# A change to a kernel

A Trainium2 kernel in raw Bass. Each change is traced through the code before it is run; then its result is given, and at the end why.

## The inputs

From the reference program:

~~~python
kernel_name = 'mk_adj_resnorm_d1_adj_r2_b74223'
_drawn_inputs = setup_inputs
def setup_inputs(seed: int=0):
    np.random.seed(seed)
    _w = jnp.asarray
    def _rec_inputs():
        import jax
        import jax.numpy as jnp
        _gk = jax.random.key(seed)
        x = -0.000125 + 0.9999 * jax.random.normal(jax.random.fold_in(_gk, 1), (16, 512, 512), jnp.float32)
        _a = jax.random.bernoulli(jax.random.fold_in(_gk, 2), 0.0078125, (16, 512, 512))
        _a = jnp.logical_or(_a, jnp.swapaxes(_a, -1, -2))
        _a = jnp.logical_or(_a, jnp.eye(512, dtype=bool))
        _af = _a.astype(jnp.float32)
        _af = _af * jax.random.uniform(jax.random.fold_in(_gk, 3), (16, 512, 512), jnp.float32, 0.05, 0.999994)
        adj = _af
        return (x, adj)
    x, adj = _rec_inputs()
    def _L0_gnn_setup():
        import jax, jax.numpy as jnp
        import numpy as np
        B, N, H, E = (64, 256, 512, 4)
        BN_EPS = 1e-05
        key = jax.random.key(seed)
        ks = jax.random.split(key, 6)
        x = jax.random.normal(ks[0], (B, N, H), dtype=jnp.float32)
        adj = jax.random.uniform(ks[1], (B, N, N), dtype=jnp.float32)
        stdv = 1.0 / np.sqrt(H)
        expert_w = jax.random.uniform(ks[2], (E, H, H), minval=-stdv, maxval=stdv, dtype=jnp.float32)
        r_std = 1.0 / np.sqrt(H)
        router_w = jax.random.uniform(ks[3], (H, E), minval=-r_std, maxval=r_std, dtype=jnp.float32)
        router_b = jax.random.uniform(ks[4], (E,), minval=-r_std, maxval=r_std, dtype=jnp.float32)
        bn_gamma = jnp.ones((E, H), dtype=jnp.float32)
        bn_beta = jnp.zeros((E, H), dtype=jnp.float32)
        return {'x': x, 'adj': adj, 'router_w': router_w, 'router_b': router_b, 'expert_w': expert_w, 'bn_gamma': bn_gamma, 'bn_beta': bn_beta}
    _L0_gnn_all = _L0_gnn_setup()
    _L0_gnn_in = {k: v for k, v in _L0_gnn_all.items() if k in ('router_w', 'router_b', 'expert_w', 'bn_gamma', 'bn_beta')}
    del _L0_gnn_all
    return {'x': x, 'adj': adj, 'L0_gnn_router_w': _L0_gnn_in['router_w'], 'L0_gnn_router_b': _L0_gnn_in['router_b'], 'L0_gnn_expert_w': _L0_gnn_in['expert_w'], 'L0_gnn_bn_gamma': _L0_gnn_in['bn_gamma'], 'L0_gnn_bn_beta': _L0_gnn_in['bn_beta']}
def setup_inputs(seed=0):
    import zlib
    import numpy as np
    out = dict(_drawn_inputs(seed))
    spreads = {'L0_gnn_bn_gamma': (1.0, 0.2), 'L0_gnn_bn_beta': (0.0, 0.1)}
    factors = {}
    for name, (base, spread) in spreads.items():
        noise = np.random.default_rng([zlib.crc32(name.encode()), seed]).standard_normal(out[name].shape)
        drawn = base * np.exp(spread * noise) if base else spread * noise
        out[name] = jnp.asarray(drawn.astype(out[name].dtype))
    for name, factor in factors.items():
        out[name] = (out[name] * factor).astype(out[name].dtype)
    return out
~~~

## The kernel

This version passes the check below. Lines that stand in the diff are not repeated here, as marked.

~~~python
from contextlib import ExitStack
import concourse.bass as bass
from concourse import mybir
P = 128
F32 = mybir.dt.float32
F32R = mybir.dt.float32r
I32 = mybir.dt.int32
ALU = mybir.AluOpType
ACT = mybir.ActivationFunctionType
AX_X = mybir.AxisListType.X
def build(nc, x, adj_t, w, router_wt, router_b, gamma, beta, out):
    B, N, H = x.shape
    E = w.shape[0]
    C = H // P
    SLOT = C * N
    LOADS = 4
    X0, OUT0, T0 = 0, 6, 6 + B
    SLOTS = T0 + 2
    BN_EPS = LN_EPS = 1e-5
    assert N == H == C * P
    x_by4 = x.rearrange("b (p c) h -> b p (c h)", c=C)
    adj_by4 = adj_t.rearrange("b (p c) n -> b p (c n)", c=C)
    w_v = w.rearrange("e (c p) k -> e p c k", p=P)
    x_rows = x.rearrange("b (c p) h -> b p c h", p=P)
    out_rows = out.rearrange("b (c p) h -> b p c h", p=P)
    with ExitStack() as ctx:
        def sb(name, shape, dt=F32):
            return ctx.enter_context(nc.sbuf_tensor(name, shape, dt))
        def sem(name):
            return ctx.enter_context(nc.semaphore(name))
        arena = sb("arena", [P, SLOTS * SLOT])
        base = nc.lookup_mloc("arena").addr
        def split_part(name, slot):
            return nc.alloc_sbuf_tensor_at(name, [P, C, N], F32R, offset=base + slot * SLOT * 4)
        xhi, xlo = split_part("xhi", 0), split_part("xlo", 1)
# ... lines 36 to 46 stand in the diff
        xsum = sb("xsum", [P, H])
        junk = sb("junk", [P, H])
        racc = sb("router_partial", [P, E])
        ones = sb("ones", [P, P])
        ident = sb("ident", [P, P])
        scores = sb("scores", [P, E])
        best = sb("best", [P, 1])
        rank = sb("rank", [P, E])
        high = sb("high", [P, 1])
        down = sb("down", [P, E])
        top1 = sb("top1", [P, B], I32)
        top1f = sb("top1f", [P, B])
        iota = sb("iota", [P, E])
        mask = sb("mask", [P, E, B])
        cnt = sb("cnt", [P, E])
        rcnt = sb("rcnt", [P, E])
        st6 = sb("bn_parts", [P, C, 6])
        half_sq = sb("half_sq", [P, C, 2])
        half_sum = sb("half_sum", [P, C, 2])
        mv = sb("sums_of_batch", [P, B, 2, C])
        tot = sb("expert_sums", [P, E, 2, C])
        avg = sb("expert_means", [P, E, 2, C])
        var = sb("expert_var", [P, E, C])
        std = sb("expert_std", [P, E, C])
# ... lines 71 to 88 stand in the diff
        xlo_done, alo_done, wlo_done, tlo_done = sem("xlo_done"), sem("alo_done"), sem("wlo_done"), sem("tlo_done")
        xsum_step, xsum_done, racc_done = sem("xsum_step"), sem("xsum_done"), sem("racc_done")
        scores_done, scores_read = sem("scores_done"), sem("scores_read")
        best_done, rank_done, high_done, top1_done = sem("best_done"), sem("rank_done"), sem("high_done"), sem("top1_done")
        t_full = sem("t_full")
        t_used = sem("t_used")
        o_full = sem("o_full")
        o_kept = sem("o_kept")
        bn_done, half_step, mv_done = sem("bn_done"), sem("half_step"), sem("mv_done")
        coef_step = sem("coef_step")
        var_done, std_done = sem("var_done"), sem("std_done")
        coef_done = sem("coef_done")
        loaded_row = [sem(f"loaded_row{q}") for q in range(LOADS)]
        aff_v, aff_a = sem("aff_v"), sem("aff_a")
# ... lines 103 to 140 stand in the diff
                    j = j0 + q
# ... lines 142 to 192 stand in the diff
                    act.wait_ge(t_used, (C - 1) * (i - 1) + c + 1)
                elif not first:
                    act.wait_ge(o_full, C * i)
                nc.scalar.activation(thi[:, c, :], t_bank[c][:, :], ACT.Copy).then_inc(thi_done, 1)
            def keep(i):
                for c in range(C):
                    act.wait_ge(o_full, C * i + c + 1)
                    nc.scalar.activation(slot(OUT0 + i, c), o_bank[c][:, :], ACT.Copy).then_inc(o_kept, 1)
            def step(i, keeps=True, w=True, following=True, first=False):
                if keeps:
                    keep(i - 2)
                if w:
                    w_hi(i - 1, first=isinstance(i, int) and i == 1)
                if following:
                    x_hi(i + 1)
                t_hi(i, 0, first)
                if following:
# ... lines 210 to 224 stand in the diff
            def affine(j, q, first=False):
                if not first:
                    act.wait_ge(turned, C * (j - 1))
                for c in range(AFF_DVE, C):
# ... lines 229 to 234 stand in the diff
                    nc.scalar.activation(squares[c], slot(X0 + j, c), ACT.Square, bias=nm[q][:, c:c + 1],
                                         accum_out=ssq[q][:, c:c + 1]).then_inc(sq_done, 1)
                act.wait_ge(sq_done, C * (j + 1))
                if not (isinstance(j, int) and j < 2):
                    act.wait_ge(rs_done, j - 1)
                nc.scalar.activation(sd[q][:, :], ssq[q][:, :], ACT.Sqrt, bias=eps[:, 0:1],
                                     scale=1.0 / H).then_inc(sd_done, 1)
            act.wait_ge(coef_done, 1)
            affine(0, 0, first=True)
# ... lines 244 to 257 stand in the diff
            nc.vector.memset(eps[:, :], BN_EPS).then_inc(const_set, 1)
# ... lines 259 to 275 stand in the diff
                                        ALU.subtract).then_inc(tlo_done, 1)
            def route(i, first=False):
                if first:
                    dve.wait_ge(loaded_const, 64)
                else:
                    dve.wait_ge(scores_done, i)
                dve.wait_ge(xsum_done, i + 1)
                for e in range(E):
                    if e or not first:
# ... lines 285 to 297 stand in the diff
                dve.wait_ge(best_done, i + 1)
                nc.vector.scalar_tensor_tensor(rank[:, :], scores[:, :], best[:, 0:1], down[:, :], ALU.is_ge,
                                               ALU.mult).then_inc(rank_done, 1)
                dve.wait_ge(rank_done, i + 1)
                nc.vector.tensor_reduce(high[:, :], rank[:, :], AX_X, ALU.max).then_inc(high_done, 1)
                dve.wait_ge(high_done, i + 1)
                nc.vector.tensor_scalar(top1[:, bass.ds(i, 1)], high[:, :], -1.0, float(E), ALU.mult,
                                        ALU.add).then_inc(top1_done, 1)
            def bn(i, first=False):
                for c in range(C):
                    dve.wait_ge(o_kept, C * i + c + 1)
                    if not first and not c:
                        dve.wait_ge(mv_done, 2 * i)
                    nc.vector.bn_stats(st6[:, c, :], slot(OUT0 + i, c)).then_inc(bn_done, 1)
                m, v = (st6[:, :, :].rearrange("p c (h s) -> p c h s", h=2)[:, :, :, t] for t in (1, 2))
                dve.wait_ge(bn_done, C * (i + 1))
                nc.vector.tensor_tensor(half_sq[:, :, :], m, m, ALU.mult).then_inc(half_step, 1)
                nc.vector.tensor_tensor(mv[:, bass.ds(i, 1), 0].rearrange("p b c -> p (b c)"), m[:, :, 0], m[:, :, 1],
                                        ALU.add).then_inc(mv_done, 1)
                dve.wait_ge(half_step, 2 * i + 1)
                nc.vector.scalar_tensor_tensor(half_sum[:, :, :], half_sq[:, :, :], N / 2, v, ALU.mult,
                                               ALU.add).then_inc(half_step, 1)
# ... lines 320 to 331 stand in the diff
                if following:
                    a_lo(i + 1)
                t_lo(i, 1)
                t_lo(i, 2)
# ... lines 336 to 374 stand in the diff
            dve.wait_ge(std_done, 1)
            link(nc.vector.reciprocal(std[:, :, :], std[:, :, :]))
            link(nc.vector.tensor_tensor(ab[:, :, 0], std[:, :, :], gb[:, 0], ALU.mult))
            link(nc.vector.tensor_tensor(ab[:, :, 1], mean_e, ab[:, :, 0], ALU.mult))
            link(nc.vector.tensor_tensor(ab[:, :, 1], gb[:, 1], ab[:, :, 1], ALU.subtract))
            by_batch = prod.rearrange("p (s b e) -> p s b e", s=2 * C, b=B)
            link(nc.vector.tensor_tensor(
                by_batch,
                ab[:, :, :, :].rearrange("p e s c -> p (s c) e").unsqueeze(2).broadcast_to([P, 2 * C, B, E]),
                mask[:, :, :].rearrange("p e b -> p b e").unsqueeze(1).broadcast_to([P, 2 * C, B, E]), ALU.mult))
            nc.vector.tensor_reduce(abb[:, :, :, :].rearrange("p s c b -> p (s c) b"), by_batch, AX_X,
                                    ALU.add).then_inc(coef_done, 1)
            dve.wait_ge(coef_done, 1)
            def affine(j, q, first=False):
                if not first:
                    dve.wait_ge(turned, C * (j - 1))
                for c in range(AFF_DVE):
                    nc.vector.tensor_scalar(slot(T0 + q, c), slot(OUT0 + j, c), abb[:, 0, c, bass.ds(j, 1)],
                                            abb[:, 1, c, bass.ds(j, 1)], ALU.mult, ALU.add).then_inc(aff_v, 1)
            def rows(j, q, l):
                dve.wait_ge(loaded_row[l], (j - l) * (16 // LOADS) + 16)
                for c in range(C):
                    dve.wait_ge(turned, C * j + c + 1)
                    nc.vector.scalar_tensor_tensor(slot(X0 + j, c), bank[C * q + c][:, :], 0.0, slot(X0 + j, c), ALU.max,
# ... lines 399 to 411 stand in the diff
            affine(1, 1, first=True)
            rows(0, 0, 0)
            affine(2, 0)
            rows(1, 1, 1)
            final(0, 0)
            with dve.Fori(2, B - 5, 4) as j0:
                for u in range(4):
                    j, q = j0 + u, u % 2
                    affine(j + 1, 1 - q)
                    rows(j, q, (2 + u) % LOADS)
                    final(j - 1, 1 - q)
            affine(B - 1, 1)
            rows(B - 2, 0, (B - 2) % LOADS)
            final(B - 3, 1)
            rows(B - 1, 1, (B - 1) % LOADS)
            final(B - 2, 0)
            final(B - 1, 1)
        @block.tensor
        def _(pe):
            def product(dst, parts, start, stop):
                (shi, slo), (mhi, mlo) = parts
# ... lines 433 to 452 stand in the diff
                        mm = product(t_bank[h][:, :], ((xhi[:, m, cols], xlo[:, m, cols]), (ahi[:, m, :], alo[:, m, :])),
# ... lines 454 to 463 stand in the diff
                        mm = product(o_bank[k][:, :], ((whi[:, h, cols], wlo[:, h, cols]), (thi[:, h, :], tlo[:, h, :])),
                                     h == 0, h == C - 1)
                        if h == C - 1:
# ... lines 467 to 479 stand in the diff
                for n in range(C):
                    if not first:
                        pe.wait_ge(summed, C * (j - 2) + n + 1)
                    for k in range(C):
                        mm = nc.tensor.transpose(bank[C * q + n][:, k * P:(k + 1) * P],
                                                 arena[:, (T0 + q) * SLOT + k * N + n * P:][:, 0:P], ident[:, :])
                    mm.then_inc(turned, 1)
            pe.wait_ge(ident_set, 2)
            pe.wait_ge(o_kept, C * B)
            turn(0, 0, first=True)
            turn(1, 1, first=True)
            with pe.Fori(2, B - 1, 2) as j0:
                for q in range(2):
                    turn(j0 + q, q)
def kernel(x, adj, L0_gnn_router_w, L0_gnn_router_b, L0_gnn_expert_w, L0_gnn_bn_gamma, L0_gnn_bn_beta):
    import numpy as np
    import concourse.bacc as bacc
    from concourse import mybir as mb
    from concourse.bass_utils import run_bass_kernel_spmd
    E, H = L0_gnn_bn_gamma.shape
    layout = {
        "x": np.ascontiguousarray(x),
        "adj_t": np.ascontiguousarray(np.swapaxes(adj, 1, 2)),
        "w": np.ascontiguousarray(L0_gnn_expert_w),
        "router_wt": np.ascontiguousarray(np.transpose(L0_gnn_router_w)).reshape(-1),
        "router_b": np.ascontiguousarray(L0_gnn_router_b),
        "gamma": np.ascontiguousarray(np.transpose(np.reshape(L0_gnn_bn_gamma, (E, H // 128, 128)), (2, 0, 1))),
        "beta": np.ascontiguousarray(np.transpose(np.reshape(L0_gnn_bn_beta, (E, H // 128, 128)), (2, 0, 1))),
    }
    nc = bacc.Bacc("TRN2", target_bir_lowering=False, num_devices=1)
    aps = [nc.dram_tensor(f"{k}_dram", v.shape, mb.dt.float32, kind="ExternalInput").ap() for k, v in layout.items()]
    out = nc.dram_tensor("out_dram", layout["x"].shape, mb.dt.float32, kind="ExternalOutput").ap()
    build(nc, *aps, out)
    r = run_bass_kernel_spmd(nc, [{f"{k}_dram": v for k, v in layout.items()}], core_ids=[0])
    return r.results[0]["out_dram"]
~~~

## The check

Each version is built for the chip and then run in the instruction-level simulator with its race detector on. The run must end, and the outputs must be finite and agree with the reference within bounds. A version can fail by a data race, a semaphore race, a deadlock, NaN or inf, wrong values, a read of memory that it has not written, or a refusal by the build. The simulator fills memory that was never written with NaN and refuses most reads of bytes that still belong to an earlier tile.

## Change 1, to the kernel above

~~~diff
--- before.py
+++ after.py
@@ -36,11 +36,15 @@
         ahi, alo = split_part("ahi", 2), split_part("alo", 3)
         whi, wlo = split_part("whi", 4), split_part("wlo", 5)
         thi, tlo = split_part("thi", T0), split_part("tlo", T0 + 1)
+        xhi0, xlo0 = split_part("xhi0", OUT0), split_part("xlo0", OUT0 + 1)
+        ahi0, alo0 = split_part("ahi0", OUT0 + 2), split_part("alo0", OUT0 + 3)
+        whi_last, wlo_last = split_part("whi_last", 2), split_part("wlo_last", 3)
         def slot(s, c=None, n=1):
             if c is None:
                 return arena[:, bass.ds(s * SLOT, SLOT)]
             return arena[:, bass.ds(s * SLOT + c * N, n * N)]
-        x_stage, a_stage, w_stage = OUT0 + B - 2, OUT0 + B - 1, 5
+        by_chunk = arena[:, :].rearrange("p (s n) -> p s n", n=N)
+        x_stage, a_stage, w_stage, w_stage_last = OUT0 + B - 2, OUT0 + B - 1, 5, 3
         rw = sb("router_w_rows", [P, E, H])
         rb = sb("router_b_rows", [P, E])
         gb = sb("gamma_beta", [P, 2, E, C])
@@ -71,18 +75,20 @@
         ab = sb("scale_shift", [P, E, 2, C])
         abb = sb("scale_shift_of_batch", [P, 2, C, B])
         eps = sb("eps", [P, 1])
-        s1 = [sb(f"rowsum{q}", [P, C]) for q in range(2)]
-        nm = [sb(f"negmean{q}", [P, C]) for q in range(2)]
-        ssq = [sb(f"rowsq{q}", [P, C]) for q in range(2)]
-        sd = [sb(f"rowstd{q}", [P, C]) for q in range(2)]
-        rs = [sb(f"rowrstd{q}", [P, C]) for q in range(2)]
+        row_stats = sb("row_stats", [P, 6, 2, C])
+        s1, nm, ssq, sd, rs, nmr = ([row_stats[:, t, q] for q in range(2)] for t in range(6))
+        weight = xsum[:, 0:2 * E * B].rearrange("p (s e b) -> p s e b", s=2, e=E)
+        last_share = xsum[:, 2 * E * B:2 * E * (B + C)].rearrange("p (s e c) -> p s e c", s=2, e=E)
         prod = rw[:, 0, :]
         squares = [junk[:, :]] + [rw[:, e, :] for e in range(1, C)]
         bank = [ctx.enter_context(nc.psum_tensor(f"bank{i}", [P, 512], F32)) for i in range(8)]
         t_bank, o_bank = bank[:4], bank[4:]
         scores_ps = t_bank[C - 1]
         loaded_const = sem("loaded_const")
-        loaded_x, loaded_a, loaded_w = sem("loaded_x"), sem("loaded_a"), sem("loaded_w")
+        loaded_xc = [sem(f"loaded_x_chunk{c}") for c in range(C)]
+        loaded_ac = [sem(f"loaded_a_chunk{c}") for c in range(C)]
+        loaded_x, loaded_a = sem("loaded_x"), sem("loaded_a")
+        loaded_w, loaded_w_last = sem("loaded_w"), sem("loaded_w_last")
         const_set = sem("const_set")
         ident_set = sem("ident_set")
         xhi_done, ahi_done, whi_done, thi_done = sem("xhi_done"), sem("ahi_done"), sem("whi_done"), sem("thi_done")
@@ -103,38 +109,52 @@
         turned = sem("turned")
         summed = sem("summed")
         nm_done, sq_done, sd_done, rs_done = sem("nm_done"), sem("sq_done"), sem("sd_done"), sem("rs_done")
-        fin_done = sem("fin_done")
+        nmr_done = sem("nmr_done")
+        fin_done, fin_a = sem("fin_done"), sem("fin_a")
         stored = sem("stored")
         AFF_DVE = 2
         AFF_ACT = C - AFF_DVE
+        FIN_DVE = 3
+        FIN_ACT = C - FIN_DVE
         block = ctx.enter_context(nc.Block())
         @block.sync
         def _(sp):
-            def load_xa(i, first=False):
-                if not first:
-                    sp.wait_ge(xlo_done, i)
-                    sp.wait_ge(xsum_done, i)
+            def load_chunks(i):
+                for c in range(C):
+                    if i:
+                        sp.wait_ge(xlo_done, C * (i - 1) + c + 1)
+                        sp.wait_ge(xsum_done, i)
+                    sp.dma_start(slot(x_stage, c), x_by4[i, :, c * H:(c + 1) * H]).then_inc(loaded_xc[c], 16)
+                    if i:
+                        sp.wait_ge(alo_done, C * (i - 1) + c + 1)
+                    sp.dma_start(slot(a_stage, c), adj_by4[i, :, c * N:(c + 1) * N]).then_inc(loaded_ac[c], 16)
+            def load_xa(i):
+                sp.wait_ge(xlo_done, C * i)
+                sp.wait_ge(xsum_done, i)
                 sp.dma_start(slot(x_stage), x_by4[bass.ds(i, 1)].rearrange("b p f -> (b p) f")).then_inc(loaded_x, 16)
-                if not first:
-                    sp.wait_ge(alo_done, i)
+                sp.wait_ge(alo_done, C * i)
                 sp.dma_start(slot(a_stage), adj_by4[bass.ds(i, 1)].rearrange("b p f -> (b p) f")).then_inc(loaded_a, 16)
-            load_xa(0, first=True)
+            load_chunks(0)
             sp.dma_start(rw[:, :, :].rearrange("p e h -> p (e h)"), router_wt.partition_broadcast(P)).then_inc(loaded_const, 16)
             sp.dma_start(rb[:, :], router_b.partition_broadcast(P)).then_inc(loaded_const, 16)
             sp.dma_start(gb[:, 0], gamma).then_inc(loaded_const, 16)
             sp.dma_start(gb[:, 1], beta).then_inc(loaded_const, 16)
-            load_xa(1)
+            load_chunks(1)
             with sp.Fori(2, B) as i:
                 load_xa(i)
             def load_rows(j, q):
                 sp.dma_start(slot(X0 + j).rearrange("p (c h) -> p c h", c=C),
                              x_rows[bass.ds(j, 1)].rearrange("b p c h -> (b p) c h")).then_inc(loaded_row[q], 16)
             def store_rows(j):
-                sp.wait_ge(fin_done, C * (j + 1))
+                sp.wait_ge(fin_done, FIN_DVE * (j + 1))
+                sp.wait_ge(fin_a, FIN_ACT * (j + 1))
                 sp.dma_start(out_rows[bass.ds(j, 1)].rearrange("b p c h -> (b p) c h"),
                              slot(X0 + j).rearrange("p (c h) -> p c h", c=C)).then_inc(stored, 16)
             sp.wait_ge(t_full, C * B)
-            for j in range(LOADS):
+            for j in range(2):
+                load_rows(j, j)
+            sp.wait_ge(o_full, C * B)
+            for j in range(2, LOADS):
                 load_rows(j, j)
             with sp.Fori(0, B - 2 * LOADS + 1, LOADS) as j0:
                 for q in range(LOADS):
@@ -142,51 +162,80 @@
                     sp.wait_ge(summed, C * (j + 1))
                     load_rows(j + LOADS, q)
                     store_rows(j)
-            for j in range(B - LOADS, B):
+            for j in range(B - LOADS, B - 1):
                 store_rows(j)
-            sp.wait_ge(stored, 16 * B)
+            for h in range(2):
+                sp.wait_ge(fin_done, FIN_DVE * (B - 1) + (C // 2 if h == 0 else FIN_DVE))
+                if h:
+                    sp.wait_ge(fin_a, FIN_ACT * B)
+                cs = slice(h * C // 2, (h + 1) * C // 2)
+                sp.dma_start(out_rows[B - 1, :, cs, :],
+                             slot(X0 + B - 1).rearrange("p (c h) -> p c h", c=C)[:, cs, :]).then_inc(stored, 16)
+            sp.wait_ge(stored, 16 * (B + 1))
         @block.gpsimd
         def _(pool):
             nc.gpsimd.memset(ident[:, :], 0.0).then_inc(ident_set, 1)
             pool.wait_ge(ident_set, 1)
             nc.gpsimd.affine_select(out=ident[:, :], in_=ident[:, :], compare_op=ALU.not_equal, fill=1.0, base=0,
                                     pattern=[[-1, P]], channel_multiplier=1).then_inc(ident_set, 1)
-            def load_w(i, first=False):
+            def load_w(i, first=False, last=False):
                 pool.wait_ge(top1_done, i + 1)
-                if not first:
+                if last:
+                    pool.wait_ge(t_full, C * B)
+                elif not first:
                     pool.wait_ge(o_full, C * i)
                 e = pool.value_load(top1[0:1, bass.ds(i, 1)], min_val=0, max_val=E - 1)
-                pool.dma_start(slot(w_stage).rearrange("p (c k) -> p c k", c=C),
-                             w_v[bass.ds(e, 1)].rearrange("e p c k -> (e p) c k")).then_inc(loaded_w, 16)
-            def sum_x(i, first=False):
-                pool.wait_ge(loaded_x, 16 * (i + 1))
-                if not first:
+                pool.dma_start(slot(w_stage_last if last else w_stage).rearrange("p (c k) -> p c k", c=C),
+                               w_v[bass.ds(e, 1)].rearrange("e p c k -> (e p) c k")).then_inc(loaded_w_last if last else loaded_w, 16)
+            def sum_x(i, chunks=False):
+                if chunks:
+                    pool.wait_ge(loaded_xc[0], 16 * (i + 1))
+                    pool.wait_ge(loaded_xc[1], 16 * (i + 1))
+                else:
+                    pool.wait_ge(loaded_x, 16 * (i - 1))
+                if not (chunks and i == 0):
                     pool.wait_ge(racc_done, E * i)
                 nc.gpsimd.tensor_tensor(xsum[:, :], slot(x_stage, 0), slot(x_stage, 1), ALU.add).then_inc(xsum_step, 1)
                 for c in range(2, C):
+                    if chunks:
+                        pool.wait_ge(loaded_xc[c], 16 * (i + 1))
                     pool.wait_ge(xsum_step, (C - 2) * i + c - 1)
                     nc.gpsimd.tensor_tensor(xsum[:, :], xsum[:, :], slot(x_stage, c),
                                             ALU.add).then_inc(xsum_done if c == C - 1 else xsum_step, 1)
-            sum_x(0, first=True)
-            sum_x(1)
+            sum_x(0, chunks=True)
+            sum_x(1, chunks=True)
             load_w(0, first=True)
             with pool.Fori(1, B - 1) as i:
                 sum_x(i + 1)
                 load_w(i)
-            load_w(B - 1)
+            load_w(B - 1, last=True)
         @block.scalar
         def _(act):
-            def split_hi(dst, stage, loaded, used, used_at, done, i, first=False):
-                act.wait_ge(loaded, 16 * (i + 1))
-                if not first:
-                    act.wait_ge(used, used_at)
-                nc.scalar.activation(dst[:, :, :].rearrange("p c n -> p (c n)"), slot(stage), ACT.Copy).then_inc(done, 1)
-            def x_hi(i, first=False):
-                split_hi(xhi, x_stage, loaded_x, t_full, C * i, xhi_done, i, first)
-            def a_hi(i, first=False):
-                split_hi(ahi, a_stage, loaded_a, t_full, C * i, ahi_done, i, first)
-            def w_hi(i, first=False):
-                split_hi(whi, w_stage, loaded_w, o_full, C * i, whi_done, i, first)
+            def x_hi(i):
+                act.wait_ge(loaded_x, 16 * (i - 1))
+                act.wait_ge(t_full, C * i)
+                for c in range(C):
+                    nc.scalar.activation(xhi[:, c, :], slot(x_stage, c), ACT.Copy).then_inc(xhi_done, 1)
+            def a_hi(i):
+                act.wait_ge(loaded_a, 16 * (i - 1))
+                act.wait_ge(t_full, C * i)
+                for c in range(C):
+                    nc.scalar.activation(ahi[:, c, :], slot(a_stage, c), ACT.Copy).then_inc(ahi_done, 1)
+            def chunk_hi(i, c, x_part, a_part):
+                act.wait_ge(loaded_xc[c], 16 * (i + 1))
+                nc.scalar.activation(x_part[:, c, :], slot(x_stage, c), ACT.Copy).then_inc(xhi_done, 1)
+                act.wait_ge(loaded_ac[c], 16 * (i + 1))
+                nc.scalar.activation(a_part[:, c, :], slot(a_stage, c), ACT.Copy).then_inc(ahi_done, 1)
+            def w_hi(i, first=False, last=False):
+                if last:
+                    act.wait_ge(loaded_w_last, 16)
+                else:
+                    act.wait_ge(loaded_w, 16 * (i + 1))
+                if not first and not last:
+                    act.wait_ge(o_full, C * i)
+                for c in range(C):
+                    nc.scalar.activation((whi_last if last else whi)[:, c, :], slot(w_stage_last if last else w_stage, c),
+                                         ACT.Copy).then_inc(whi_done, 1)
             def t_hi(i, c, first=False):
                 act.wait_ge(t_full, C * i + c + 1)
                 if not first and c < C - 1:
@@ -210,15 +259,21 @@
                     a_hi(i + 1)
                 for c in range(1, C):
                     t_hi(i, c, first)
-            x_hi(0, first=True)
-            a_hi(0, first=True)
-            step(0, keeps=False, w=False, first=True)
+            for c in range(C):
+                chunk_hi(0, c, xhi0, ahi0)
+            for c in range(C - 1):
+                chunk_hi(1, c, xhi, ahi)
+            t_hi(0, 0, first=True)
+            t_hi(0, 1, first=True)
+            chunk_hi(1, C - 1, xhi, ahi)
+            t_hi(0, 2, first=True)
+            t_hi(0, 3, first=True)
             step(1, keeps=False)
             with act.Fori(2, B - 1) as i:
                 step(i)
             step(B - 1, following=False)
             keep(B - 2)
-            w_hi(B - 1)
+            w_hi(B - 1, last=True)
             keep(B - 1)
             act.wait_ge(var_done, 1)
             nc.scalar.activation(std[:, :, :], var[:, :, :], ACT.Sqrt, bias=eps[:, 0:1]).then_inc(std_done, 1)
@@ -229,6 +284,12 @@
                     nc.scalar.activation(slot(T0 + q, c), slot(OUT0 + j, c), ACT.Identity,
                                          bias=abb[:, 1, c, bass.ds(j, 1)],
                                          scale=abb[:, 0, c, bass.ds(j, 1)]).then_inc(aff_a, 1)
+            def final(j, q):
+                act.wait_ge(nmr_done, j + 1)
+                for c in range(FIN_DVE, C):
+                    y = by_chunk[:, bass.ds((X0 + j) * C + c, 1), :].rearrange("p a n -> p (a n)")
+                    nc.scalar.activation(y, y, ACT.Identity, bias=nmr[q][:, c:c + 1],
+                                         scale=rs[q][:, c:c + 1]).then_inc(fin_a, 1)
             def rows(j, q):
                 act.wait_ge(nm_done, j + 1)
                 for c in range(C):
@@ -244,14 +305,19 @@
             affine(1, 1, first=True)
             rows(0, 0)
             affine(2, 0)
+            final(0, 0)
             rows(1, 1)
             with act.Fori(2, B - 3, 2) as j0:
                 for q in range(2):
                     affine(j0 + q + 1, 1 - q)
+                    final(j0 + q - 1, 1 - q)
                     rows(j0 + q, q)
             affine(B - 1, 1)
+            final(B - 3, 1)
             rows(B - 2, 0)
+            final(B - 2, 0)
             rows(B - 1, 1)
+            final(B - 1, 1)
         @block.vector
         def _(dve):
             nc.vector.memset(ones[:, :], 1.0).then_inc(const_set, 1)
@@ -259,17 +325,28 @@
             for e in range(E):
                 nc.vector.memset(iota[:, e:e + 1], float(e)).then_inc(const_set, 1)
                 nc.vector.memset(down[:, e:e + 1], float(E - e)).then_inc(const_set, 1)
-            def flat(t):
-                return t[:, :, :].rearrange("p c n -> p (c n)")
+            def lo(dst, src, hi, c):
+                return nc.vector.tensor_tensor(dst[:, c, :], slot(src, c), hi[:, c, :].bitcast(F32), ALU.subtract)
             def x_lo(i):
-                dve.wait_ge(xhi_done, i + 1)
-                nc.vector.tensor_tensor(flat(xlo), slot(x_stage), flat(xhi).bitcast(F32), ALU.subtract).then_inc(xlo_done, 1)
+                for c in range(C):
+                    dve.wait_ge(xhi_done, C * i + c + 1)
+                    lo(xlo, x_stage, xhi, c).then_inc(xlo_done, 1)
             def a_lo(i):
-                dve.wait_ge(ahi_done, i + 1)
-                nc.vector.tensor_tensor(flat(alo), slot(a_stage), flat(ahi).bitcast(F32), ALU.subtract).then_inc(alo_done, 1)
-            def w_lo(i):
-                dve.wait_ge(whi_done, i + 1)
-                nc.vector.tensor_tensor(flat(wlo), slot(w_stage), flat(whi).bitcast(F32), ALU.subtract).then_inc(wlo_done, 1)
+                for c in range(C):
+                    dve.wait_ge(ahi_done, C * i + c + 1)
+                    lo(alo, a_stage, ahi, c).then_inc(alo_done, 1)
+            def chunk_lo(i, c, x_parts, a_parts):
+                dve.wait_ge(xhi_done, C * i + c + 1)
+                lo(x_parts[1], x_stage, x_parts[0], c).then_inc(xlo_done, 1)
+                dve.wait_ge(ahi_done, C * i + c + 1)
+                lo(a_parts[1], a_stage, a_parts[0], c).then_inc(alo_done, 1)
+            def w_lo(i, last=False):
+                for c in range(C):
+                    dve.wait_ge(whi_done, C * i + c + 1)
+                    if last:
+                        lo(wlo_last, w_stage_last, whi_last, c).then_inc(wlo_done, 1)
+                    else:
+                        lo(wlo, w_stage, whi, c).then_inc(wlo_done, 1)
             def t_lo(i, c):
                 dve.wait_ge(thi_done, C * i + c + 1)
                 nc.vector.tensor_tensor(tlo[:, c, :], t_bank[c][:, :], thi[:, c, :].bitcast(F32),
@@ -285,13 +362,13 @@
                         dve.wait_ge(racc_done, E * i + e)
                     nc.vector.tensor_tensor_reduce(junk[:, :], xsum[:, :], rw[:, e, :], 1.0, 0.0, ALU.mult, ALU.add,
                                                    racc[:, e:e + 1]).then_inc(racc_done, 1)
-            def pick(i, first=False):
+            def pick(i, first=False, bank=scores_ps):
                 dve.wait_ge(scores_done, i + 1)
                 if first:
                     dve.wait_ge(const_set, 2 + 2 * E)
                 else:
                     dve.wait_ge(top1_done, i)
-                nc.vector.scalar_tensor_tensor(scores[:, :], scores_ps[:, 0:E], 1.0 / N, rb[:, :], ALU.mult,
+                nc.vector.scalar_tensor_tensor(scores[:, :], bank[:, 0:E], 1.0 / N, rb[:, :], ALU.mult,
                                                ALU.add).then_inc(scores_read, 1)
                 dve.wait_ge(scores_read, i + 1)
                 nc.vector.tensor_reduce(best[:, :], scores[:, :], AX_X, ALU.max).then_inc(best_done, 1)
@@ -320,12 +397,12 @@
                 dve.wait_ge(half_step, 2 * i + 2)
                 nc.vector.tensor_tensor(mv[:, bass.ds(i, 1), 1].rearrange("p b c -> p (b c)"), half_sum[:, :, 0],
                                         half_sum[:, :, 1], ALU.add).then_inc(mv_done, 1)
-            def step(i, stats=True, w=True, following=True, first=False):
+            def step(i, stats=True, picks=True, following=True):
                 if stats:
                     bn(i - 2, first=isinstance(i, int) and i == 2)
-                if w:
-                    w_lo(i - 1)
-                pick(i, first)
+                if picks:
+                    pick(i)
+                w_lo(i - 1)
                 if following:
                     x_lo(i + 1)
                 t_lo(i, 0)
@@ -336,39 +413,54 @@
                 if following:
                     route(i + 1)
                 t_lo(i, 3)
-            x_lo(0)
-            a_lo(0)
+            for c in range(C):
+                chunk_lo(0, c, (xhi0, xlo0), (ahi0, alo0))
             route(0, first=True)
-            step(0, stats=False, w=False, first=True)
-            step(1, stats=False)
+            for c in range(C - 1):
+                chunk_lo(1, c, (xhi, xlo), (ahi, alo))
+            t_lo(0, 0)
+            t_lo(0, 1)
+            chunk_lo(1, C - 1, (xhi, xlo), (ahi, alo))
+            t_lo(0, 2)
+            t_lo(0, 3)
+            pick(0, first=True, bank=o_bank[0])
+            route(1)
+            pick(1, bank=o_bank[1])
+            step(1, stats=False, picks=False)
             step(2)
             with dve.Fori(3, B - 1) as i:
                 step(i)
             step(B - 1, following=False)
             bn(B - 2)
-            w_lo(B - 1)
+            w_lo(B - 1, last=True)
             count = [0]
             def link(ins):
                 count[0] += 1
                 ins.then_inc(coef_step, 1)
                 dve.wait_ge(coef_step, count[0])
             dve.wait_ge(top1_done, B)
+            dve.wait_ge(mv_done, 2 * (B - 1))
             link(nc.vector.tensor_copy(top1f[:, :], top1[:, :]))
             link(nc.vector.tensor_tensor(mask[:, :, :], iota[:, :].unsqueeze(2).broadcast_to([P, E, B]),
                                          top1f[:, :].unsqueeze(1).broadcast_to([P, E, B]), ALU.is_equal))
             link(nc.vector.tensor_reduce(cnt[:, :], mask[:, :, :], AX_X, ALU.add))
             link(nc.vector.tensor_scalar(cnt[:, :], cnt[:, :], 1.0, None, ALU.max))
             link(nc.vector.reciprocal(rcnt[:, :], cnt[:, :]))
+            for s, scale in enumerate((0.5, 1.0 / N)):
+                link(nc.vector.scalar_tensor_tensor(weight[:, s], mask[:, :, :], scale,
+                                                    rcnt[:, :].unsqueeze(2).broadcast_to([P, E, B]), ALU.mult, ALU.mult))
+            for s in range(2):
+                by_expert = prod[:, 0:E * C * (B - 1)].rearrange("p (e c b) -> p e c b", e=E, c=C)
+                link(nc.vector.tensor_tensor(
+                    by_expert, mv[:, 0:B - 1, s].rearrange("p b c -> p c b").unsqueeze(1).broadcast_to([P, E, C, B - 1]),
+                    weight[:, s, :, 0:B - 1].unsqueeze(2).broadcast_to([P, E, C, B - 1]), ALU.mult))
+                link(nc.vector.tensor_reduce(tot[:, :, s], by_expert, AX_X, ALU.add))
             bn(B - 1)
             dve.wait_ge(mv_done, 2 * B)
-            by_expert = prod.rearrange("p (e s b) -> p e s b", e=E, s=2 * C)
-            link(nc.vector.tensor_tensor(
-                by_expert, mv[:, :, :, :].rearrange("p b s c -> p (s c) b").unsqueeze(1).broadcast_to([P, E, 2 * C, B]),
-                mask[:, :, :].unsqueeze(2).broadcast_to([P, E, 2 * C, B]), ALU.mult))
-            link(nc.vector.tensor_reduce(tot[:, :, :, :].rearrange("p e s c -> p e (s c)"), by_expert, AX_X, ALU.add))
-            for s, scale in enumerate((0.5, 1.0 / N)):
-                link(nc.vector.scalar_tensor_tensor(avg[:, :, s], tot[:, :, s], scale,
-                                                    rcnt[:, :].unsqueeze(2).broadcast_to([P, E, C]), ALU.mult, ALU.mult))
+            for s in range(2):
+                link(nc.vector.tensor_tensor(last_share[:, s], mv[:, B - 1, s].unsqueeze(1).broadcast_to([P, E, C]),
+                                             weight[:, s, :, B - 1].unsqueeze(2).broadcast_to([P, E, C]), ALU.mult))
+                link(nc.vector.tensor_tensor(avg[:, :, s], tot[:, :, s], last_share[:, s], ALU.add))
             mean_e, sq_e = avg[:, :, 0], avg[:, :, 1]
             link(nc.vector.tensor_tensor(var[:, :, :], mean_e, mean_e, ALU.mult))
             nc.vector.tensor_tensor(var[:, :, :], sq_e, var[:, :, :], ALU.subtract).then_inc(var_done, 1)
@@ -399,13 +491,15 @@
                                                    ALU.add, accum_out=s1[q][:, c:c + 1]).then_inc(summed, 1)
                 dve.wait_ge(summed, C * (j + 1))
                 if not (isinstance(j, int) and j < 2):
-                    dve.wait_ge(fin_done, C * (j - 1))
+                    dve.wait_ge(fin_done, FIN_DVE * (j - 1))
+                    dve.wait_ge(fin_a, FIN_ACT * (j - 1))
                 nc.vector.tensor_scalar(nm[q][:, :], s1[q][:, :], -1.0 / H, None, ALU.mult).then_inc(nm_done, 1)
             def final(j, q):
                 dve.wait_ge(sd_done, j + 1)
                 nc.vector.reciprocal(rs[q][:, :], sd[q][:, :]).then_inc(rs_done, 1)
                 dve.wait_ge(rs_done, j + 1)
-                for c in range(C):
+                nc.vector.tensor_tensor(nmr[q][:, :], nm[q][:, :], rs[q][:, :], ALU.mult).then_inc(nmr_done, 1)
+                for c in range(FIN_DVE):
                     nc.vector.tensor_scalar(slot(X0 + j, c), slot(X0 + j, c), nm[q][:, c:c + 1], rs[q][:, c:c + 1],
                                             ALU.add, ALU.mult).then_inc(fin_done, 1)
             affine(0, 0, first=True)
@@ -433,20 +527,26 @@
                 nc.tensor.matmul(dst, shi, mhi, start=start, stop=False)
                 nc.tensor.matmul(dst, shi, mlo, start=False, stop=False)
                 return nc.tensor.matmul(dst, slo, mhi, start=False, stop=stop)
-            def aggregate(i, first=False):
-                pe.wait_ge(alo_done, i + 1)
+            def score(i, dst):
+                pe.wait_ge(racc_done, E * (i + 1))
+                nc.tensor.matmul(dst[:, 0:E], ones[:, :], racc[:, :], start=True, stop=True).then_inc(scores_done, 1)
+            def aggregate_0():
+                for m in range(C):
+                    pe.wait_ge(alo_done, m + 1)
+                    for h in range(C):
+                        cols = slice(h * P, (h + 1) * P)
+                        mm = product(t_bank[h][:, :], ((xhi0[:, m, cols], xlo0[:, m, cols]), (ahi0[:, m, :], alo0[:, m, :])),
+                                     m == 0, m == C - 1)
+                        if m == C - 1:
+                            mm.then_inc(t_full, 1)
+            def aggregate(i, scores=True):
+                pe.wait_ge(alo_done, C * (i + 1))
                 for h in range(C):
-                    if not first:
-                        pe.wait_ge(tlo_done, C * (i - 1) + h + 1)
-                    if h == 1:
-                        if not first:
-                            pe.wait_ge(tlo_done, C * i)
-                        else:
-                            pe.wait_ge(const_set, 1)
-                        pe.wait_ge(racc_done, E * (i + 1))
-                        nc.tensor.matmul(scores_ps[:, 0:E], ones[:, :], racc[:, :], start=True,
-                                         stop=True).then_inc(scores_done, 1)
-                    if h == C - 1:
+                    pe.wait_ge(tlo_done, C * (i - 1) + h + 1)
+                    if scores and h == 1:
+                        pe.wait_ge(tlo_done, C * i)
+                        score(i, scores_ps)
+                    if scores and h == C - 1:
                         pe.wait_ge(scores_read, i + 1)
                     for m in range(C):
                         cols = slice(h * P, (h + 1) * P)
@@ -454,10 +554,12 @@
                                      m == 0, m == C - 1)
                     mm.then_inc(t_full, 1)
             def project(i, first=False):
-                pe.wait_ge(wlo_done, i + 1)
-                if not first:
+                if first:
+                    pe.wait_ge(scores_read, 2)
+                else:
                     pe.wait_ge(o_kept, C * i)
                 for h in range(C):
+                    pe.wait_ge(wlo_done, C * i + h + 1)
                     pe.wait_ge(tlo_done, C * i + h + 1)
                     for k in range(C):
                         cols = slice(k * P, (k + 1) * P)
@@ -467,13 +569,24 @@
                             mm.then_inc(o_full, 1)
                     if h < C - 1:
                         mm.then_inc(t_used, 1)
-            aggregate(0, first=True)
-            aggregate(1)
+            aggregate_0()
+            pe.wait_ge(const_set, 1)
+            score(0, o_bank[0])
+            aggregate(1, scores=False)
+            score(1, o_bank[1])
             project(0, first=True)
             with pe.Fori(2, B) as i:
                 aggregate(i)
                 project(i - 1)
-            project(B - 1)
+            pe.wait_ge(wlo_done, C * B)
+            pe.wait_ge(tlo_done, C * B)
+            for k in range(C):
+                pe.wait_ge(o_kept, C * (B - 2) + k + 1)
+                for h in range(C):
+                    cols = slice(k * P, (k + 1) * P)
+                    mm = product(o_bank[k][:, :], ((whi_last[:, h, cols], wlo_last[:, h, cols]), (thi[:, h, :], tlo[:, h, :])),
+                                 h == 0, h == C - 1)
+                mm.then_inc(o_full, 1)
             def turn(j, q, first=False):
                 pe.wait_ge(aff_v, AFF_DVE * (j + 1))
                 pe.wait_ge(aff_a, AFF_ACT * (j + 1))
~~~

### Trace

1. Hunks in order, with B=16, C=4, E=4 and 2048-float slots.
- Aliases: xhi0/xlo0/ahi0/alo0 on slots 6–9, whi_last/wlo_last on 2–3, `w_stage_last`=3, `by_chunk`.
- Scratch: `row_stats` replaces ten tensors; `weight` and `last_share` live in `xsum`; chunk load semaphores and `loaded_w_last` are added.
- SP: chunked loads for batches 0 and 1, later row loads, split last store.
- Pool: chunked `sum_x`, last weight into slot 3.
- ACT: per-chunk hi parts, new prologue, `final` for chunk 3.
- DVE: per-chunk lo parts, `pick` before `w_lo`, scores 0 and 1 from o_bank[0] and o_bank[1], mean over 15 batches plus the last one, `nmr`.
- PE: `aggregate_0`, `score`, last projection with k outermost.

2. Space. The arena is 24*8192 = 196608 bytes. The usable space is about 208 KiB, leaving about 16200. The small tensors (mv 512, abb 512, mask 256, tot/avg/ab 384, gb 128, var/std 128, top1/top1f 128, st6 96, halves 64 and about 140 more) make about 2350, and row_stats 192. The sum is about 15850. The fixed-offset parts add nothing, so it fits.

3. Loads of batches 0 and 1. Can chunk c of batch 1 overwrite a stage still being read? SP waits `xlo_done, C*(i-1)+c+1` = c+1, and that subtraction itself waited on `xhi_done`, so ACT and DVE are done. `xsum_done, 1` covers Pool. The adjacency chunk waits for alo_done c+1. Each loaded_xc[c] therefore has one DMA in flight at a time, so a wait for 16 cannot be met by the second DMA. The handover: `load_xa(2)` waits xlo_done 8 and ACT waits `16 * (i - 1)` = 16; at i=15 that is 224 after 14 loads. Counts agree.

4. Prologue order. ACT runs chunk_hi(0,0..3), chunk_hi(1,0..2), t_hi(0,0), t_hi(0,1), chunk_hi(1,3), t_hi(0,2), t_hi(0,3). DVE mirrors it, with `route(0)` after batch 0. Could route(0) block what it needs? It needs xsum_done 1 and loaded_const 64; SP issues the constants before any waiting load, and Pool needs only batch 0. PE `aggregate_0` needs alo_done 1..4. Its four open groups sit in four different banks, so no `start` clears another group's bits. xlo is issued before alo on DVE, whose queue the Trainium skill's ScalarE/VectorE/GpSimd FIFO statement covers for order of execution; alo is the later instruction of that chain.

5. aggregate(1) needs alo_done 8, from chunk_lo(1,3), which sits behind t_lo(0,1). That needs t_full 2 only. Bank h is rewritten after tlo_done h+1, so both the ACT and DVE reads are over. score(0) to bank 4 waits const_set 1 (ones) and racc_done 4. pick(0) then route(1) (scores_done 1), then score(1) to bank 5 with racc_done 8, then pick(1). project(0) opens banks 4–7 after `scores_read, 2`. No collision and no cycle.

6. Does the swap of `pick` and `w_lo` close a cycle? At step(2), pick(2) needs score(2), inside aggregate(2), which needs tlo_done 8, alo_done 12 and racc_done 12, all from step(1). PE reaches aggregate(2) after project(0), whose w_lo(0) comes first in step(1). load_w(0) depends on pick(0), already issued. aggregate(2) waits scores_read 3 before bank 3 and gets it from pick(2). Then project(1) waits o_kept 4 and wlo_done 5..8 from w_lo(1), after load_w(1) on top1_done 2 and o_full 4. A middle trip i=8 has the same pattern: x_hi(9) waits t_full 36, aggregate(8)'s end. It runs through.

7. Slots 6–9 as batch 0 parts: keep(0) writes slot 6 after o_full 1, an increment on PE after aggregate_0; matmuls complete in program order, as the Trainium skill's TensorE page says. keep(3) on slot 9 is later still. x_hi(2) overwrites xhi after t_full 8, when aggregate(1) is done.

8. Last weight. load_w(15) waits top1_done 16 and `t_full, C * B` = 64, so alo in slot 3 is dead; whi_last in slot 2 follows the load. `lo(wlo_last, w_stage_last, ...)` is in place at identical addresses, with whi_done 61..64 first. Row loads into slots 2 and 3 wait o_full 64; slots 0 and 1 only t_full 64, which ends the xhi/xlo readers. Slots 4 and 5 are loaded after summed 4, 8, hence after o_kept 64. The last projection waits wlo_done 64, tlo_done 64, and per bank o_kept 57..60 from keep(14); its o_full reaches 64 in k order, as keep(15) expects.

9. Coefficients. `weight` uses xsum columns 0–127, last_share 128–159. Is xsum still read by route(15)? top1_done 16 follows scores_done 16, which PE issued after racc_done 64. mv for 0–14 is covered by mv_done 30. by_expert is 240 of prod's 512 columns with three free dims; each step is linked. The mean is the sum of m*0.5/cnt over 15 batches plus batch 15 after mv_done 32: the old value. Squares scale 1/N likewise. rw[1..3] and junk are written by ACT only after coef_done.

10. Split final. ACT computes rs*y + nm*rs, the same as (y+nm)*rs. `nmr_done, j+1` follows the DVE wait on rs_done. Overwriting nm, rs, nmr for j+2 is guarded by `fin_a, FIN_ACT * (j - 1)` and fin_done 3*(j-1) in rows. ACT's own square of chunk 3 precedes: sd_done gates DVE's final.

11. Could ACT final(0) before rows(1) hang? It needs DVE final(0), behind DVE rows(1), which needs turned 8 from affine(1), already issued by ACT. DVE rows(2) needs fin_a 1 and aff_a 6, both issued before ACT rows(2). At the tail, ACT final(14) waits DVE final(14), behind DVE rows(15), which waits fin_a 14 (finals 0–13, issued) and aff_a 32 (issued). DVE final(15) needs ACT rows(15), after final(14). The ACT loop covers j=2..13 and finals 1..12; 13, 14, 15 follow with parity 1, 0, 1.

12. Stores: 15 whole, two halves, 17 = B+1. The first half waits fin_done 47, chunks 0 and 1; the second 48 and fin_a 16. `by_chunk` index (X0+j)*4+3 is the same address as slot(X0+j, 3).

13. Weighing. No fault was found in counts, shapes or orders. The riskiest new access is ACT's in-place `final` with nmr and rs shared across engines, closed by the fin_a wait in rows; next is the last weight in slot 3, closed by `t_full, C * B`. The forecast is a pass; the remaining doubt is in lines left out.

Verdict before the run: it passes the check (chance of passing: 86 in 100).

### Result

The version passed the check.

## Why change 1 passed

A near version failed with a semaphore race:

~~~text
SemaphoreRace: Pool (I-376) increments semaphore 111:loaded_w from 240 to 256 and is not ordered after Activation (I-568)'s wait for it >= 240, which can be met by Pool (I-358) (incremented it to 240) and also by this update: on hardware the wait may pass after either.
~~~

From that version to this one:

~~~diff
--- before.py
+++ after.py
@@ -88,5 +88,6 @@
         loaded_xc = [sem(f"loaded_x_chunk{c}") for c in range(C)]
         loaded_ac = [sem(f"loaded_a_chunk{c}") for c in range(C)]
-        loaded_x, loaded_a, loaded_w = sem("loaded_x"), sem("loaded_a"), sem("loaded_w")
+        loaded_x, loaded_a = sem("loaded_x"), sem("loaded_a")
+        loaded_w, loaded_w_last = sem("loaded_w"), sem("loaded_w_last")
         const_set = sem("const_set")
         ident_set = sem("ident_set")
@@ -186,5 +187,5 @@
                 e = pool.value_load(top1[0:1, bass.ds(i, 1)], min_val=0, max_val=E - 1)
                 pool.dma_start(slot(w_stage_last if last else w_stage).rearrange("p (c k) -> p c k", c=C),
-                               w_v[bass.ds(e, 1)].rearrange("e p c k -> (e p) c k")).then_inc(loaded_w, 16)
+                               w_v[bass.ds(e, 1)].rearrange("e p c k -> (e p) c k")).then_inc(loaded_w_last if last else loaded_w, 16)
             def sum_x(i, chunks=False):
                 if chunks:
@@ -227,5 +228,8 @@
                 nc.scalar.activation(a_part[:, c, :], slot(a_stage, c), ACT.Copy).then_inc(ahi_done, 1)
             def w_hi(i, first=False, last=False):
-                act.wait_ge(loaded_w, 16 * (i + 1))
+                if last:
+                    act.wait_ge(loaded_w_last, 16)
+                else:
+                    act.wait_ge(loaded_w, 16 * (i + 1))
                 if not first and not last:
                     act.wait_ge(o_full, C * i)
~~~

The weakest place is the last weight load. For earlier i, `pool.wait_ge(o_full, C * i)` puts load i after the projection of batch i-1, hence after ACT's `w_hi(i - 1)` wait. The last load waits instead for `t_full, C * B` = 64 and top1_done 16. Both can come before project(14), and `pick(15)` stands ahead of `w_lo(14)` in the DVE step, so nothing places the load after ACT's wait in `w_hi(14)`, or after the completion of load 14 that this wait counts.

The near version let that load increment `loaded_w`. The wait in `w_hi(14)` is for 16*15 = 240. The message names Activation I-568's wait for >= 240, Pool I-358 reaching 240 and Pool I-376 going from 240 to 256. By those values I-358 is likely the load of batch 14 and I-376 that of batch 15.

The passing version gives the last load `loaded_w_last`, with one increment of 16 and one wait, `act.wait_ge(loaded_w_last, 16)`. The increment to 256 is gone. The deciding rule comes from the message; the Trainium skill's DMA page agrees, asking for one semaphore per in-flight slot because a later DMA's early engine completions can fill the count.

The trace in hindsight. The outcome was right, but its reasons miss the real risk. Step 8 came nearest: it closed the bytes of slots 2 and 3 through `t_full, C * B`, and never asked whether the early load may share `loaded_w`. Step 3 applied that very test only to the chunked loads, "one DMA in flight at a time". Step 1 merely listed `loaded_w_last`, and step 13 ranked the last weight by its buffer alone.



The pass settles that the buffers of step 2 fit and, for the simulator, the ordering of ACT's in-place `final`. No step drew its reason from a left-out line; the doubt that step 13 kept about such lines has no object, since every marked gap in the kernel stands in the diff. How the near version would behave on a chip is not run.

To carry over. When one DMA of a series gets an earlier wait than the rest, check that it is still ordered after the consumer's wait for the previous load or after that load's completion; if neither holds, and the consumer waits for a count that leaves this DMA out, it needs its own semaphore or such an order, even if its buffer is separate.
